# A change to a kernel

A Trainium2 kernel in raw Bass. Each change is traced through the code before it is run; then its result is given, and at the end why.

## The inputs

From the reference program:

~~~python
kernel_name = 'mk_decoder_preln_d1_seqx_r2_0d7545'
~~~

The reference program's inputs, by name, type and shape:

~~~text
x: float32 [16, 256, 512]
ctx_1024: float32 [16, 256, 512]
fside_BxSxS2_0: float32 [16, 256, 256]
L0_attn_Wr: float32 [1024, 512]
L0_attn_br: float32 [1024]
L0_attn_Wk: float32 [1024, 512]
L0_attn_bk: float32 [1024]
L0_attn_Wv: float32 [1024, 512]
L0_attn_bv: float32 [1024]
L0_attn_Wo: float32 [512, 1024]
L0_attn_bo: float32 [512]
L0_attn_time_decay: float32 [1024]
L0_attn_U: float32 [1024]
L0_xattn_Wq: float32 [512, 512]
L0_xattn_bq: float32 [512]
L0_xattn_Wk: float32 [512, 512]
L0_xattn_bk: float32 [512]
L0_xattn_Wv: float32 [512, 512]
L0_xattn_bv: float32 [512]
L0_xattn_Wo: float32 [512, 512]
L0_xattn_bo: float32 [512]
L0_ffn_W_r: float32 [512, 512]
L0_ffn_W_k: float32 [512, 512]
L0_ffn_W_v: float32 [512, 512]
L0_ffn_mu_r: float32 [512]
L0_ffn_mu_k: float32 [512]
~~~

## The kernel

This version passes the check below. Parts that the changes do not touch are left out, as marked.

~~~python
import math
from contextlib import ExitStack
import concourse.bass as bass
from concourse import mybir
F32 = mybir.dt.float32
F32R = mybir.dt.float32r
ALU = mybir.AluOpType
ACT = mybir.ActivationFunctionType
AX = mybir.AxisListType
P = 128
B, T, C = 16, 256, 512
BT = 2
# ... lines 13 to 15 left out
KC = C // P
H = 1024
HC = H // P
# ... lines 19 to 26 left out
def wait(eng, sem, value):
    if not isinstance(value, int) or value > 0:
        eng.wait_ge(sem, value)
def over_tiles(eng, body, tail=1):
# ... lines 31 to 35 left out
def is_first(i):
    return isinstance(i, int) and i == 0
def is_last(i):
    return isinstance(i, int) and i == NT - 1
def tile_of(dram, i):
    if isinstance(i, int):
        return dram[i * BT:(i + 1) * BT].rearrange("b (h p) c -> p (b h) c", p=P)
    return dram[bass.ds(i * BT, BT)].rearrange("b (h p) c -> p (b h) c", p=P)
def three(pe, out, pairs, before=None):
# ... lines 45 to 52 left out
def fold(pe, sh, a, b, banks, chunks, before=None):
    for e in chunks:
# ... lines 55 to 57 left out
        for j in (1, 0, 3, 2):
            if e == 0 and before:
                before(j)
            cols = slice(j * P, (j + 1) * P)
# ... lines 62 to 66 left out
class Shared:
    def __init__(self, nc, ctx):
        def sb(name, shape):
            return ctx.enter_context(nc.sbuf_tensor(name, shape, F32))
# ... lines 71 to 85 left out
        self.id_sb = sb("ident_sb", [P, P])
        self.xin, self.xres = sb("xin", [P, SUB, C]), sb("xres", [P, SUB, C])
        self.bcol = sb("bcol", [P, 3, KC])
        self.out_row = sb("out_row", [P, C])
        self.mu_sb = sb("mu_sb", [P, 2, KC])
        self.stats, self.mv = sb("stats", [P, SUB, 6]), sb("mv", [P, SUB, 2])
        self.rstd, self.half, self.eps = sb("rstd", [P, SUB]), sb("half", [P, SUB]), sb("eps", [P, SUB])
# ... lines 93 to 95 left out
        self.fold_hi = {m: self.slot(f"b_{m}_hi", F32R, j) for m, j in (("wq", 12), ("wk", 13), ("wv", 10), ("wo", 11))}
        self.fold_lo = {m: self.slot(f"b_{m}_lo", F32R, 2 * j) for j, m in enumerate(("wq", "wk", "wv", "wo"))}
        self.fold_high, self.wq_rest, self.wk_rest, self.fold_done, self.bias_left = (
            ctx.enter_context(nc.semaphore(n)) for n in ("fold_high", "wq_rest", "wk_rest", "fold_done", "bias_left"))
        self.qb = sb("qb", [P, KC])
        self.k_or_row = sb("k_or_row", [P, BT * (T + 2)])
        self.rk_row = self.k_or_row[:, 0:C]
        self.bqk = sb("bqk", [P, 1])
        self.bwide = self.slot("bwide", F32, 8)
# ... lines 105 to 108 left out
        self.x2_in = ctx.enter_context(nc.semaphore("x2_in"))
    def slot(self, name, dt, j, n=1):
        return self.nc.alloc_sbuf_tensor_at(name, [P, n * KC, C], dt,
                                             offset=self.slot_base + j * KC * C * 4)
def attention_pass(nc, sh, x, w_kvr, wo_t, cols, bo_b, trem, scanmask, ident, x1, cross):
    with ExitStack() as ctx:
        def sb(name, shape, dt=F32):
            return ctx.enter_context(nc.sbuf_tensor("a_" + name, shape, dt))
        def sem(name):
            return ctx.enter_context(nc.semaphore("a_" + name))
# ... lines 119 to 125 stand in the diff
        xt_lo = (sh.slot("a_xt_lo", F32R, 13), sb("xu_lo", [P, KC, N], F32R))
        bo_sb, trem_sb, mask_sb = sb("bo", [P, C]), sb("trem", [P, T]), sb("mask", [P, BT * (T + 1)])
        col = sb("col", [P, 5, HC])
        nbr, buk, negw = (sb(n, [P, HC]) for n in ("nbr", "buk", "negw"))
        shift, nmr = sb("shift", [P, 1]), sb("nmr", [P, SUB])
        eu, euv, yy = (sb(n, [P, BT, T]) for n in ("eu", "euv", "yy"))
        ee, ss, sv = (sb(n, [P, BT * (T + 1)]) for n in ("ee", "ss", "sv"))
        y_hi, y_lo = sb("y_hi", [P, 2, N], F32R), sb("y_lo", [P, 2, N], F32R)
# ... lines 134 to 136 left out
        flat = lambda a: a[:, :, :].rearrange("p b t -> p (b t)")
        ps = {m: sh.bank[j][:, :].rearrange("p (b t) -> p b t", b=BT) for j, m in enumerate(WM)}
        work, acc = sh.bank[3], sh.bank[4:]
        work3 = work[:, :].rearrange("p (b t) -> p b t", b=BT)
        def turn_bank(i, k):
# ... lines 142 to 148 stand in the diff
        mixed = {m: sem("mixed_" + m) for m in WM}
        edge_k, edge_v = sem("edge_k"), sem("edge_v")
        eu_exp, e_exp, r_exp, ln_done, rc_done, yhi_done, xhi_done, whi_done, normed = (
            sem(n) for n in ("eu_exp", "e_exp", "r_exp", "ln_done", "rc_done", "yhi_done", "xhi_done", "whi_done",
                             "normed"))
        arg_done, eu_clip, e_clip, ev_done, euv_done, s_scan, sv_scan, t_done, d_done, q_done, rd_done, y_done = (
            sem(n) for n in ("arg_done", "eu_clip", "e_clip", "ev_done", "euv_done", "s_scan", "sv_scan", "t_done",
                             "d_done", "q_done", "rd_done", "y_done"))
        xlo_done, st_done, mv_done, res_done, setup = (
            sem(n) for n in ("xlo_done", "st_done", "mv_done", "res_done", "setup"))
        bwide_done, dots_done = sem("bwide_done"), sem("dots_done")
        b_done, a_done, ylo_done, veps_done, nmean_done, rstd_made, rstd_done, bo_added, consts_set = (
# ... lines 161 to 174 stand in the diff
                body(i, 1)
                body(i + 1, 0)
            body(NT - 1, 1)
        block = ctx.enter_context(nc.Block())
        @block.sync
# ... lines 180 to 198 stand in the diff
                sp.wait_ge(res_done, i * SUB)
                sp.dma_start(tile_of(x1, i - 1), xres[:, :, :]).then_inc(stored, 16)
                sp.wait_ge(stored, i * 16)
                sp.dma_start(xres[:, :, :], tile_of(x, i)).then_inc(res_in, 16)
            for i in (NT - 1, NT):
                sp.wait_ge(res_done, i * SUB)
                sp.dma_start(tile_of(x1, i - 1), xres[:, :, :]).then_inc(stored, 16)
                if i < NT:
                    sp.wait_ge(stored, i * 16)
                    sp.dma_start(xres[:, :, :], tile_of(x, i)).then_inc(res_in, 16)
                    for m in WM:
                        sp.wait_ge(proj[m], i * HC + KC)
                    for m in ("wq", "wk", "wv", "wo"):
                        sp.dma_start(sh.fold_raw[m][:, :, :], cross[m]).then_inc(sh.fold_in, 16)
                    sp.wait_ge(turned, NT * KC)
                    sp.dma_start(xin[:, :, :], tile_of(x1, 0)).then_inc(sh.x1_in, 16)
# ... lines 215 to 217 left out
        def _(pe):
            te = nc.tensor
            def turn(i, k):
                wait(pe, normed, i * SUB + SUB)
                if not is_first(i):
                    wait(pe, xlo_done, i * KC + k)
                    wait(pe, y_done, (i - 1) * HC + 3 + k)
                for s in range(SUB):
                    last = te.transpose(turn_bank(i, k)[:, s * P:(s + 1) * P], xin[:, s, k * P:(k + 1) * P],
                                        id_sb[:, :])
                last.then_inc(turned, 1)
# ... lines 229 to 231 left out
            def project(m, i, par, c):
                g = i * HC + c
                def split(k):
                    wait(pe, xlo_done, i * KC + k + 1)
                if is_first(i):
                    pe.wait_ge(wlo_done[m], c + 1)
                wait(pe, {"k": arg_done, "v": ev_done, "r": d_done}[m], g)
                three(te, flat(ps[m]), [operands(m, par, c, k) for k in range(KC)],
                      split if c == 0 and m == "k" else None).then_inc(proj[m], 1)
            def output(i, c):
                g = i * HC + c
                if is_first(i):
                    pe.wait_ge(wlo_done["o"], c + 1)
# ... lines 245 to 262 left out
            raw = sh.fold_raw
            pe.wait_ge(consts_in, 16 * NCONST)
            for k in range(KC):
                turn(0, k)
            def body(i, par):
                for c in range(HC):
# ... lines 269 to 272 left out
                    if is_last(i) and c == HC - 1:
# ... lines 274 to 276 left out
                        bias_product(sh.bank[0][:, :], lambda e: wide(2, e),
                                     lambda e: raw["wk"][:, e, :]).then_inc(sh.bias_folded, 1)
                    if c >= LAG:
                        output(i, c - LAG)
                    elif not is_first(i):
                        output(i - 1, HC + c - LAG)
            in_pairs(pe, body)
            pe.wait_ge(ev_done, LAST)
            bias_product(sh.bank[1][:, :], lambda e: wide(0, e),
                         lambda e: raw["wq"][:, e, :]).then_inc(sh.bias_folded, 1)
            output(NT - 1, HC - 2)
            pe.wait_ge(dots_done, 1 + KC)
            one = mask_sb[:, 1:2]
            te.matmul(sh.bank[0][:, 0:1], wide(3, 0), one, start=True, stop=True).then_inc(sh.bias_folded, 1)
            pe.wait_ge(d_done, LAST)
            bias_product(sh.bank[2][:, :], lambda e: wide(1, e),
                         lambda e: raw["wo"][:, e, :]).then_inc(sh.bias_folded, 1)
# ... lines 294 to 298 left out
            fold(te, sh, "wq", "wk", sh.bank, (0,), bank_left)
            output(NT - 1, HC - 1)
            fold(te, sh, "wq", "wk", sh.bank, range(1, KC)).then_inc(sh.fold_done, 1)
        @block.scalar
        def _(act):
# ... lines 304 to 311 stand in the diff
                sc.activation(xin[:, s, :], xin[:, s, :], ACT.Identity, bias=nmr[:, s:s + 1],
                              scale=rstd[:, s:s + 1]).then_inc(normed, 1)
            def xt_high(i, par, k):
                wait(act, turned, i * KC + k + 1)
                if not is_first(i):
                    wait(act, proj["r"], (i - 1) * HC)
                sc.activation(xt_hi[par][:, k, :], turn_bank(i, k)[:, :], ACT.Copy).then_inc(xhi_done, 1)
            def leave(m, g):
# ... lines 320 to 328 left out
                sc.activation(u3[:, :, 1:], ps[m][:, :, :], ACT.Copy, scale=MIX[m]).then_inc(left[m], 1)
            def edge(m, g, done):
                act.wait_ge(mixed[m], g + 1)
                sc.activation(ps[m][:, :, T - 1:T], u3[:, :, T - 1:T], ACT.Copy).then_inc(done, 1)
            def exp_u(g, c):
# ... lines 334 to 336 left out
                sc.activation(eu[:, :, :], ps["k"][:, :, :], ACT.Exp, bias=buk[:, c:c + 1]).then_inc(eu_exp, 1)
            def exp_e(g, c):
                act.wait_ge(arg_done, g + 1)
                sc.activation(ee3[:, :, 1:], ee3[:, :, 1:], ACT.Exp, bias=col[:, 1, c:c + 1]).then_inc(e_exp, 1)
            def exp_r(g, c):
                act.wait_ge(mixed["r"], g + 1)
                sc.activation(ps["r"][:, :, 0:T - 1], ps["r"][:, :, 0:T - 1], ACT.Exp, bias=nbr[:, c:c + 1],
                              scale=-1.0).then_inc(r_exp, 1)
                sc.activation(ps["r"][:, :, T - 1:T], u3[:, :, T - 1:T], ACT.Exp, bias=nbr[:, c:c + 1],
                              scale=-1.0).then_inc(r_exp, 1)
            def log_d(g, evicted):
# ... lines 348 to 350 left out
                sc.activation(work3[:, :, :], ss3[:, :, 0:T], ACT.Ln, scale=2.0 ** -LN_SHIFT).then_inc(ln_done, 1)
            def first_reciprocal(g):
                act.wait_ge(ln_done, g + 1)
                sc.activation(work3[:, :, :], work3[:, :, :], ACT.Exp, scale=-1.0,
                              bias=shift[:, 0:1]).then_inc(rc_done, 1)
            def y_high(g, c):
                act.wait_ge(y_done, g + 1)
                wait(act, wo_done, g - 1)
                sc.activation(y_hi[:, c % 2, :], flat(yy), ACT.Copy).then_inc(yhi_done, 1)
            for s in range(SUB):
                normalise(0, s)
            for n in range(4):
# ... lines 363 to 368 stand in the diff
                for c in range(HC):
# ... lines 370 to 378 stand in the diff
                    edge("k", g, edge_k)
                    exp_u(g, c)
                    leave("v", g)
                    exp_e(g, c)
                    if back:
# ... lines 384 to 389 stand in the diff
                    exp_r(g, c)
                    k = c - 3
                    if 0 <= k < KC and ahead:
                        xt_high(i + 1, 1 - par, k)
                        log_d(g, (i + 1) * KC + k + 1)
                    else:
                        log_d(g, 0)
            def fold_split_high(e, a, b):
                for m in (a, b):
                    sc.activation(sh.fold_hi[m][:, e, :], sh.fold_raw[m][:, e, :], ACT.Copy).then_inc(sh.fold_high, 1)
# ... lines 400 to 404 left out
            y_high(LAST - 1, HC - 1)
            act.wait_ge(proj["r"], LAST)
            for e in range(KC):
                fold_split_high(e, "wv", "wo")
        @block.vector
        def _(dve):
# ... lines 411 to 417 stand in the diff
                ve.tensor_tensor(xt_lo[par][:, k, :], turn_bank(i, k)[:, :], xt_hi[par][:, k, :].bitcast(F32),
                                 ALU.subtract).then_inc(xlo_done, 1)
            def mix(m, g):
                dve.wait_ge(left[m], g + 1)
                ve.scalar_tensor_tensor(out=ps[m][:, :, 0:T - 1], in0=ps[m][:, :, 1:T], scalar=1.0 - MIX[m],
                                        in1=u3[:, :, 0:T - 1], op0=ALU.mult, op1=ALU.add).then_inc(mixed[m], 1)
            def decayed(g, c):
                dve.wait_ge(eu_exp, g + 1)
                ve.scalar_tensor_tensor(out=ee3[:, :, 1:],
                                        in0=trem_sb[:, :].unsqueeze(1).to_broadcast([P, BT, T]),
# ... lines 428 to 433 left out
            def scan_e(g):
                dve.wait_ge(e_clip, g + 1)
                ve.tensor_tensor_scan(ss[:, :], mask_sb[:, :], ee[:, :], 0.0, ALU.mult, ALU.add).then_inc(s_scan, 1)
            def weigh(g, c):
                dve.wait_ge(edge_v, g + 1)
                wait(dve, a_done, g)
                ve.scalar_tensor_tensor(out=euv[:, :, :], in0=ps["v"][:, :, :], scalar=col[:, 2, c:c + 1],
                                        in1=eu[:, :, :], op0=ALU.add, op1=ALU.mult).then_inc(euv_done, 1)
                dve.wait_ge(s_scan, g + 1)
                ve.scalar_tensor_tensor(out=ee3[:, :, 1:], in0=ps["v"][:, :, :], scalar=col[:, 2, c:c + 1],
                                        in1=ee3[:, :, 1:], op0=ALU.add, op1=ALU.mult).then_inc(ev_done, 1)
            def scan_ev(g):
                dve.wait_ge(ev_done, g + 1)
                ve.tensor_tensor_scan(sv[:, :], mask_sb[:, :], ee[:, :], 0.0, ALU.mult, ALU.add).then_inc(sv_scan, 1)
# ... lines 448 to 466 left out
            def statistics(i, s):
                if is_first(i):
                    dve.wait_ge(x0_in[s], 16)
                elif s == 0:
                    dve.wait_ge(x_in, i * 16)
                ve.bn_stats(stats[:, s, :], xin[:, s, :]).then_inc(st_done, 1)
# ... lines 473 to 475 left out
            def residual(i, subs):
                if 0 in subs:
                    wait(dve, wo_done, i * HC + HC)
                    wait(dve, bo_added, i + 1)
                for s in subs:
                    ve.tensor_tensor(xres[:, s, :], xres[:, s, :], acc[s][:, :], ALU.subtract).then_inc(res_done, 1)
# ... lines 482 to 484 left out
                statistics(0, s)
            dve.wait_ge(st_done, SUB)
            aggregate(0)
            dve.wait_ge(consts_in, 16 * NCONST)
            ve.tensor_scalar(nbr[:, :], col[:, 0, :], -1.0, None, ALU.mult).then_inc(setup, 1)
            ve.tensor_tensor(buk[:, :], col[:, 1, :], col[:, 4, :], ALU.add).then_inc(setup, 1)
# ... lines 491 to 496 stand in the diff
                dve.wait_ge(proj["v"], (NT - 1) * HC + KC)
                for j, b in enumerate((1, 2, 0)):
                    ve.tensor_copy(sh.bwide[:, j, :].rearrange("p (k r) -> p k r", k=KC),
                                   sh.bcol[:, b, :].unsqueeze(2).to_broadcast([P, KC, P])
                                   ).then_inc(bwide_done, 1)
                ve.tensor_tensor_reduce(out=sh.bwide[:, 3, C - KC:], in0=sh.bcol[:, 0, :],
# ... lines 503 to 505 left out
                ve.tensor_copy(sh.bwide[:, 3, 0:P], sh.bqk[:, 0:1].to_broadcast([P, P])
                               ).then_inc(bwide_done, 1)
            def body(i, par):
                for c in range(HC):
# ... lines 510 to 518 stand in the diff
                    decayed(g, c)
                    if back:
# ... lines 521 to 528 stand in the diff
                    weigh(g, c)
                    mix("r", g)
                    scan_ev(g)
                    one_plus(g)
# ... lines 533 to 538 stand in the diff
                    if c == 1:
                        if ahead:
                            dve.wait_ge(st_done, (i + 1) * SUB + SUB)
                        if not is_first(i):
                            residual(i - 1, (0, 1))
                        if ahead:
                            aggregate(i + 1)
                    if is_last(i) and c == HC - 2:
# ... lines 547 to 553 left out
            for c in range(KC):
                dve.wait_ge(dots_done, c + 1)
                ve.tensor_tensor_reduce(out=sh.bwide[:, 3, P:2 * P], in0=sh.bank[0][:, c * P:(c + 1) * P],
                                        in1=id_sb[:, :], scale=1.0, scalar=0.0, op0=ALU.mult, op1=ALU.add,
# ... lines 558 to 575 left out
        def _(pool):
            gp = nc.gpsimd
            def rstd_of(i):
                wait(pool, mv_done, i * SUB + SUB)
                wait(pool, normed, i * SUB)
                gp.tensor_tensor(rstd[:, :], mv[:, :, 1], eps[:, :], ALU.add).then_inc(veps_done, 1)
                gp.tensor_scalar(nmr[:, :], mv[:, :, 0], -1.0, None, ALU.mult).then_inc(nmean_done, 1)
                pool.wait_ge(veps_done, i + 1)
                gp.tensor_tensor(rstd[:, :], rstd[:, :], half[:, :], ALU.pow).then_inc(rstd_made, 1)
                pool.wait_ge(nmean_done, i + 1)
                pool.wait_ge(rstd_made, i + 1)
# ... lines 587 to 593 stand in the diff
                pool.wait_ge(s_scan, g + 1)
                gp.tensor_tensor(ss3[:, :, 0:T], ss3[:, :, 0:T], eu[:, :, :], ALU.add).then_inc(b_done, 1)
            def above(g):
                pool.wait_ge(euv_done, g + 1)
                pool.wait_ge(sv_scan, g + 1)
                gp.tensor_tensor(sv3[:, :, 0:T], sv3[:, :, 0:T], euv[:, :, :], ALU.add).then_inc(a_done, 1)
            def y_rest(g, c):
                pool.wait_ge(yhi_done, g + 1)
                gp.tensor_tensor(y_lo[:, c % 2, :], flat(yy), y_hi[:, c % 2, :].bitcast(F32),
                                 ALU.subtract).then_inc(ylo_done, 1)
            def add_bias(i, subs):
                if 0 in subs:
                    pool.wait_ge(res_in, i * 16 + 16)
                for s in subs:
                    last = gp.tensor_tensor(xres[:, s, :], xres[:, s, :], bo_sb[:, :], ALU.add)
                if SUB - 1 in subs:
                    last.then_inc(bo_added, 1)
            gp.memset(half[:, :], -0.5).then_inc(consts_set, 1)
            gp.memset(shift[:, :], -LN_SHIFT * math.log(2.0)).then_inc(consts_set, 1)
            gp.memset(eps[:, :], LN_EPS).then_inc(consts_set, 1)
            pool.wait_ge(consts_set, 3)
# ... lines 615 to 633 stand in the diff
                        add_bias(i, (c - HC + SUB,))
                if is_first(i):
                    add_bias(i, range(SUB))
            def fold_split_rest(m, e):
                pool.wait_ge(sh.fold_high, 2 * KC * (m == "wo") + 2 * e + 2)
                gp.tensor_tensor(sh.fold_lo[m][:, e, :], sh.fold_raw[m][:, e, :], sh.fold_hi[m][:, e, :].bitcast(F32),
# ... lines 640 to 643 left out
            y_rest(LAST - 1, HC - 1)
# ... lines 645 to 647 left out
            for e in range(KC):
                fold_split_rest("wo", e)
def cross_pass(nc, sh, x1, ctx_in, ctx_t, fside, x2, ffn):
    with ExitStack() as ctx:
        def sb(name, shape, dt=F32):
            return ctx.enter_context(nc.sbuf_tensor("b_" + name, shape, dt))
        def sem(name):
            return ctx.enter_context(nc.semaphore("b_" + name))
        SCALE = 1.0 / math.sqrt(32.0)
        m_hi, m_lo, l_hi, l_lo, xt_hi, xt_lo = (
            sh.slot("b_" + n, F32R, j) for n, j in (("m_hi", 1), ("m_lo", 3), ("l_hi", 5), ("l_lo", 7),
                                                    ("xt_hi", 10), ("xt_lo", 11)))
        ct, cx = sh.slot("b_ct", F32, 8), sh.slot("b_cx", F32, 9)
        out_row, id_sb, xin, xres, stats, mv, rstd, half, eps = (
            sh.out_row, sh.id_sb, sh.xin, sh.xres, sh.stats, sh.mv, sh.rstd, sh.half, sh.eps)
        qb, rk_row, bqk = sh.qb, sh.rk_row, sh.bqk
        row_product = sb("row_product", [P, C])
        q_hi, q_lo = sh.slot("b_q_hi", F32R, 12), sh.slot("b_q_lo", F32R, 13)
        ct_hi, ct_lo = sb("ct_hi", [P, KC, N], F32R), sb("ct_lo", [P, KC, N], F32R)
# ... lines 667 to 673 left out
        x_in, res_in, cx_in, ct_in, fs_in = (sem(n) for n in ("x_in", "res_in", "cx_in", "ct_in", "fs_in"))
        stored = sh.x2_stored
        fold_done, fold_left = sh.fold_done, sem("fold_left")
        turned, q_proj, sc_done, pt_done, pc_done, out_done = (
            sem(n) for n in ("turned", "q_proj", "sc_done", "pt_done", "pc_done", "out_done"))
        xhi_done, qhi_done, exp_done, pthi_done, pchi_done, cxhi_done, cthi_done, mlhi_done = (
            sem(n) for n in ("xhi_done", "qhi_done", "exp_done", "pthi_done", "pchi_done", "cxhi_done", "cthi_done",
                             "mlhi_done"))
        xlo_done, qlo_done, sc_left, mx_done, nb_done, rinv_done, ptlo_done, pclo_done, res_done = (
            sem(n) for n in ("xlo_done", "qlo_done", "sc_left", "mx_done", "nb_done", "rinv_done", "ptlo_done",
                             "pclo_done", "res_done"))
        st_done, mv_done, normed, rq_made, rq_moved = (
            sem(n) for n in ("st_done", "mv_done", "normed", "rq_made", "rq_moved"))
        veps_done, rstd_done, bo_added, cxlo_done, ctlo_done = (
            sem(n) for n in ("veps_done", "rstd_done", "bo_added", "cxlo_done", "ctlo_done"))
        fwhi_done = sem("fwhi_done")
# ... lines 690 to 704 left out
        def _(sp):
            sp.dma_start(ct[:, :, :], ct_view(0)).then_inc(ct_in, 16)
            sp.dma_start(fs[:, :, :], fs_view(0)).then_inc(fs_in, 16)
            sp.dma_start(cx[:, :, :], tile_of(ctx_in, 0)).then_inc(cx_in, 16)
            sp.wait_ge(sh.x1_stored, 16 * NT)
            sp.dma_start(xres[:, :, :], tile_of(x1, 0)).then_inc(res_in, 16)
            sp.wait_ge(turned, KC)
            sp.wait_ge(rq_made, SUB)
            sp.dma_start(xin[:, :, :], tile_of(x1, 1)).then_inc(x_in, 16)
            sp.wait_ge(turned, 2 * KC)
            sp.wait_ge(rq_made, 2 * SUB)
            sp.dma_start(xin[:, :, :], tile_of(x1, 2)).then_inc(x_in, 16)
# ... lines 717 to 722 left out
            def body(i):
                more = not is_last(i)
                if more:
                    sp.wait_ge(cxlo_done, (i + 1) * SUB)
                    sp.dma_start(cx[:, :, :], tile_of(ctx_in, i + 1)).then_inc(cx_in, 16)
                    sp.wait_ge(sc_left, i * SUB + SUB)
                    sp.dma_start(fs[:, :, :], fs_view(i + 1)).then_inc(fs_in, 16)
                if not isinstance(i, int) or i <= NT - 3:
# ... lines 731 to 733 left out
                    sp.wait_ge(turned, i * KC + 3 * KC)
                    if isinstance(i, int) and i == NT - 3:
                        sp.dma_start(xin[:, :, :], tile_of(x2, 0)).then_inc(sh.x2_in, 16)
                    else:
                        sp.dma_start(xin[:, :, :], tile_of(x1, i + 3)).then_inc(x_in, 16)
                if is_last(i):
                    sp.wait_ge(sh.ffn_turned, KC)
                    sp.dma_start(xin[:, :, :], tile_of(x2, 1)).then_inc(sh.x2_in, 16)
                sp.wait_ge(res_done, i * SUB + SUB)
                sp.dma_start(tile_of(x2, i), xres[:, :, :]).then_inc(stored, 16)
                if more:
                    sp.wait_ge(stored, i * 16 + 16)
                    sp.dma_start(xres[:, :, :], tile_of(x1, i + 1)).then_inc(res_in, 16)
            over_tiles(sp, body, 3)
        @block.tensor
        def _(pe):
# ... lines 750 to 752 left out
            def turn(i, k):
# ... lines 754 to 764 left out
                last.then_inc(turned, 1)
# ... lines 766 to 781 left out
            def query(i, c):
                early = isinstance(i, int) and i < 2
                def split(k):
# ... lines 785 to 793 left out
                three(te, bank[c % 2][:, :],
                      [((cut(m_hi, k, c), cut(m_lo, k, c)), (xt_hi[:, k, :], xt_lo[:, k, :]))
                       for k in range(KC)], split if c == 0 and early else None).then_inc(q_proj, 1)
            def scores(i, s):
                def split(k):
# ... lines 799 to 810 left out
                three(te, bank[s][:, 0:T],
                      [((cut(q_hi, k, s), cut(q_lo, k, s)), (ct_hi[:, k, keys], ct_lo[:, k, keys]))
                       for k in range(KC)], split if s == 0 and is_first(i) else None).then_inc(sc_done, 1)
# ... lines 814 to 856 left out
            fold(te, sh, "wv", "wo", acc, (KC - 1,)).then_inc(fold_done, 1)
# ... lines 858 to 893 left out
        def _(act):
            sc = nc.scalar
            def x_high(i, k):
                wait(act, turned, i * KC + k + 1)
                sc.activation(xt_hi[:, k, :], turn_bank(i, k)[:, :], ACT.Copy).then_inc(xhi_done, 1)
            def q_high(i, c):
                wait(act, q_proj, i * KC + c + 1)
                sc.activation(q_hi[:, c, :], bank[c % 2][:, :], ACT.Identity, bias=qb[:, c:c + 1]).then_inc(qhi_done, 1)
            def context_high(i, k):
                wait(act, ct_in, i * 16 + 16)
                wait(act, sc_done, i * SUB)
                sc.activation(ct_hi[:, k, :], ct[:, k, :], ACT.Copy).then_inc(cthi_done, 1)
            def context_high2(i, s):
                wait(act, cx_in, i * 16 + 16)
                wait(act, pc_done, i * KC)
                sc.activation(cx_hi[:, s, :], cx[:, s, :], ACT.Copy).then_inc(cxhi_done, 1)
            def ffn_high(m, k):
# ... lines 911 to 913 left out
                sc.activation(ffn_slots(m)[0][:, k, :], ffn_slots(m)[1][:, k, :], ACT.Copy).then_inc(fwhi_done, 1)
# ... lines 915 to 920 left out
            def probs_high(i, b):
                wait(act, pt_done, i * BT + b + 1)
                sc.activation(pt_hi[:, b, :], bank[2 + b][:, :], ACT.Copy).then_inc(pthi_done, 1)
            def pc_high(i, c):
                wait(act, pc_done, i * KC + c + 1)
                sc.activation(pc_hi[:, c, :], bank[c % 2][:, :], ACT.Copy).then_inc(pchi_done, 1)
            def leave_ffn(k):
# ... lines 928 to 930 left out
                sc.activation(sh.xt[:, k, :, 1:], bank[2 + k % 2][:, :].rearrange("p (b t) -> p b t", b=BT),
                              ACT.Copy).then_inc(sh.xt_left, 1)
            def mixed_high_ffn(k):
                act.wait_ge(sh.r_mixed, k + 1)
                act.wait_ge(sc_done, NT * SUB)
                sc.activation(sh.mr_hi[:, k, :], sh.mixed["r"][:, k, :], ACT.Copy).then_inc(sh.r_high, 1)
            def fold_high(n):
                act.wait_ge(fold_done, n // KC + 1)
                dst = (m_hi, l_hi)[n // KC][:, n % KC, :]
                sc.activation(dst, sh.bank[n][:, :], ACT.Copy).then_inc(mlhi_done, 1)
# ... lines 941 to 992 left out
        def _(dve):
            ve = nc.vector
            def rest(out, src, high, done):
                ve.tensor_tensor(out, src, high.bitcast(F32), ALU.subtract).then_inc(done, 1)
# ... lines 997 to 1028 left out
            def residual(i):
# ... lines 1030 to 1032 left out
                for s in range(SUB):
                    ve.scalar_tensor_tensor(out=xres[:, s, :], in0=acc[s][:, :], scalar=rinv[:, s:s + 1],
                                            in1=xres[:, s, :], op0=ALU.mult, op1=ALU.add).then_inc(res_done, 1)
            def statistics(i, subs=range(SUB)):
# ... lines 1037 to 1042 left out
                else:
                    wait(dve, x_in, i * 16)
                for s in subs:
                    ve.bn_stats(stats[:, s, :], xin[:, s, :]).then_inc(st_done, 1)
# ... lines 1047 to 1155 left out
            for s in range(SUB):
                ve.bn_stats(stats[:, s, :], xin[:, s, :]).then_inc(sh.ffn_stats, 1)
        @block.gpsimd
        def _(pool):
            gp = nc.gpsimd
            def rstd_of(i):
                wait(pool, mv_done, i * SUB + SUB)
                wait(pool, normed, i * SUB)
                gp.tensor_tensor(rstd[:, :], mv[:, :, 1], eps[:, :], ALU.add).then_inc(veps_done, 1)
                wait(pool, veps_done, i + 1)
                gp.tensor_tensor(rstd[:, :], rstd[:, :], half[:, :], ALU.pow).then_inc(rstd_done, 1)
# ... lines 1167 to 1180 left out
            def add_bias(i):
                wait(pool, res_in, i * 16 + 16)
# ... lines 1183 to 1194 left out
            def body(i):
# ... lines 1196 to 1200 left out
                if not is_last(i):
                    for s in range(SUB):
                        context_rest2(i + 1, s)
                    if isinstance(i, int) and i == NT - TAIL:
# ... lines 1205 to 1209 left out
                        gp.memset(sh.xt[:, :, :, 0:1], 0.0).then_inc(sh.margin, 1)
            over_tiles(pool, body, TAIL)
def ffn_pass(nc, sh, x2, x3):
    with ExitStack() as ctx:
        def sb(name, shape, dt=F32):
            return ctx.enter_context(nc.sbuf_tensor("c_" + name, shape, dt))
        def sem(name):
            return ctx.enter_context(nc.semaphore("c_" + name))
        WM = "rkv"
        w_hi, w_lo = sh.ffn_hi, sh.ffn_lo
        mu_sb, id_sb, xin, xres, stats, mv, rstd, half, eps = (
# ... lines 1221 to 1229 left out
        x_in, res_in, stored = sh.x2_in, sem("res_in"), sem("stored")
        turned, r_proj, k_proj, v_done = sh.ffn_turned, sh.r_proj, sem("k_proj"), sem("v_done")
        xt_left = sh.xt_left
        e_exp, ln_done, rc_done, relu_done, square_done, khi_done, klo_done = (
            sem(n) for n in ("e_exp", "ln_done", "rc_done", "relu_done", "square_done", "khi_done", "klo_done"))
        diffed = sh.diffed
        mix_done = {"r": sh.r_mixed, "k": sem("mix_done_k")}
        mhi_done = {"r": sh.r_high, "k": sem("mhi_done_k")}
        mlo_done = {"r": sh.r_rest, "k": sem("mlo_done_k")}
        capped, rd_done, newton, gated, res_done, odd_res = (
            sem(n) for n in ("capped", "rd_done", "newton", "gated", "res_done", "odd_res"))
        st_done = sh.ffn_stats
        mv_done, normed, veps_done, rstd_done = (sem(n) for n in ("mv_done", "normed", "veps_done", "rstd_done"))
# ... lines 1243 to 1245 left out
        def _(sp):
            sp.wait_ge(sh.x2_stored, 16 * NT)
            sp.dma_start(xres[:, :, :], tile_of(x2, 0)).then_inc(res_in, 16)
            def body(i):
                if not isinstance(i, int) or i < NT - TAIL:
                    sp.wait_ge(turned, i * KC + 2 * KC)
                    sp.dma_start(xin[:, :, :], tile_of(x2, i + 2)).then_inc(x_in, 16)
                if is_last(i):
                    for s in range(SUB):
# ... lines 1255 to 1258 left out
                        sp.dma_start(tile_of(x3, i)[:, s:s + 1, :], xres[:, s:s + 1, :]).then_inc(stored, 16)
                    sp.wait_ge(stored, (NT - 1 + SUB) * 16)
                else:
                    sp.wait_ge(res_done, i * SUB + SUB)
                    sp.dma_start(tile_of(x3, i), xres[:, :, :]).then_inc(stored, 16)
                    sp.wait_ge(stored, i * 16 + 16)
                    sp.dma_start(xres[:, :, :], tile_of(x2, i + 1)).then_inc(res_in, 16)
            over_tiles(sp, body, TAIL)
        @block.tensor
        def _(pe):
# ... lines 1269 to 1271 left out
            def turn(i, k):
# ... lines 1273 to 1277 left out
                last.then_inc(turned, 1)
# ... lines 1279 to 1288 left out
            def key(i, c):
                def split(k):
# ... lines 1291 to 1295 left out
                three(te, bank[c % 2][:, :],
                      [((cut(w_hi["k"], k, c), cut(w_lo["k"], k, c)), (m_hi["k"][:, k, :], m_lo["k"][:, k, :]))
                       for k in range(KC)], split if c == 0 else None).then_inc(k_proj, 1)
# ... lines 1299 to 1326 left out
        def _(act):
            sc = nc.scalar
            def leave(i, k):
                wait(act, turned, i * KC + k + 1)
                for m in "rk":
                    wait(act, mix_done[m], (i - 1) * KC + k + 1)
                sc.activation(xt[:, k, :, 1:], seqs(bank[2 + k % 2][:, :]), ACT.Copy).then_inc(xt_left, 1)
            def mixed_high(m, i, k):
# ... lines 1335 to 1337 left out
                sc.activation(m_hi[m][:, k, :], mixed[m][:, k, :], ACT.Copy).then_inc(mhi_done[m], 1)
            def exp_r(i, s):
                wait(act, capped, i * SUB + s + 1)
                sc.activation(gate[:, s, :], gate[:, s, :], ACT.Exp, scale=-1.0).then_inc(e_exp, 1)
            def first_reciprocal(i, s):
                wait(act, e_exp, i * SUB + s + 1)
                wait(act, res_done, (i - 1) * SUB + s + 1)
                sc.activation(grec[:, s, :], gate[:, s, :], ACT.Ln, bias=1.0).then_inc(ln_done, 1)
                wait(act, ln_done, i * SUB + s + 1)
                sc.activation(grec[:, s, :], grec[:, s, :], ACT.Exp, scale=-1.0).then_inc(rc_done, 1)
            def relu_square(i, c):
# ... lines 1349 to 1351 left out
                sc.activation(ka[:, c % 2, :], bank[c % 2][:, :], ACT.Relu).then_inc(relu_done, 1)
                wait(act, relu_done, g + 1)
                sc.activation(ka[:, c % 2, :], ka[:, c % 2, :], ACT.Square).then_inc(square_done, 1)
# ... lines 1355 to 1357 left out
                sc.activation(k_hi[:, c, :], ka[:, c % 2, :], ACT.Copy).then_inc(khi_done, 1)
# ... lines 1359 to 1463 left out
        def _(pool):
            gp = nc.gpsimd
# ... lines 1466 to 1504 left out
        sh = Shared(nc, ctx)
# ... lines 1506 to 1556 left out
~~~

## The check

Each version is built for the chip and then run in the instruction-level simulator with its race detector on. The run must end, and the outputs must be finite and agree with the reference within bounds. A version can fail by a data race, a semaphore race, a deadlock, NaN or inf, wrong values, a read of memory that it has not written, or a refusal by the build. The simulator fills memory that was never written with NaN and refuses most reads of bytes that still belong to an earlier tile.

## Change 1, to the kernel above

~~~diff
--- before.py
+++ after.py
@@ -119,7 +119,12 @@
         WM = "kvr"
         w_hi = {m: sh.slot(f"a_w{m}_hi", F32R, 2 * j, 2) for j, m in enumerate(WM)}
         w_lo = {m: sh.slot(f"a_w{m}_lo", F32R, 6 + 2 * j, 2) for j, m in enumerate(WM)}
-        wo_hi, wo_lo = sb("wo_hi", [P, HC, C], F32R), sb("wo_lo", [P, HC, C], F32R)
+        w_raw = {m: sh.slot(f"a_w{m}_raw", F32, 6 + 2 * j, 2) for j, m in enumerate(WM)}
+        wo_base = -(-nc.sbuf_base // 32) * 32
+        sb("wo", [P, 2, HC, C])
+        wo_hi = nc.alloc_sbuf_tensor_at("a_wo_hi", [P, HC, C], F32R, offset=wo_base)
+        wo_lo = nc.alloc_sbuf_tensor_at("a_wo_lo", [P, HC, C], F32R, offset=wo_base + HC * C * 4)
+        wo_raw = nc.alloc_sbuf_tensor_at("a_wo_raw", [P, HC, C], F32, offset=wo_base + HC * C * 4)
         xin, xres, id_sb, stats, mv, rstd, half, eps = (
             sh.xin, sh.xres, sh.id_sb, sh.stats, sh.mv, sh.rstd, sh.half, sh.eps)
         xt_hi = (sh.slot("a_xt_hi", F32R, 12), sb("xu_hi", [P, KC, N], F32R))
@@ -142,7 +147,9 @@
             return acc[k] if is_first(i) else work
         consts_in, x_in, res_in, stored = sem("consts_in"), sem("x_in"), sem("res_in"), sh.x1_stored
         x0_in = [sem(f"x0_in{s}") for s in range(SUB)]
-        stage_in = [sem(f"stage_in{j}") for j in range(4)]
+        first_in = [sem(f"first_in{j}") for j in range(4)]
+        chunk_in = [sem(f"chunk_in{c}") for c in range(HC)]
+        bo_in = sem("bo_in")
         proj = {m: sem("proj_" + m) for m in WM}
         wo_done, turned = sem("wo_done"), sem("turned")
         left = {m: sem("left_" + m) for m in WM}
@@ -161,14 +168,22 @@
             sem(n) for n in ("b_done", "a_done", "ylo_done", "veps_done", "nmean_done", "rstd_made", "rstd_done",
                              "bo_added", "consts_set"))
         wlo_done = {m: sem("wlo_done_" + m) for m in "kvro"}
-        NCONST = 5
-        STAGED = 4 * HC
+        NCONST = 4
+        AHEAD = 2
         LAST = NT * HC
         def piece(n):
             c, m = divmod(n, 4)
             if m == 3:
                 return wo_t[c], wo_hi[:, c, :], wo_lo[:, c, :]
             return w_kvr[WM[m]][c], w_hi[WM[m]][:, c, :], w_lo[WM[m]][:, c, :]
+        def raw(n):
+            c, m = divmod(n, 4)
+            return (wo_raw if m == 3 else w_raw[WM[m]])[:, c, :]
+        def wait_piece(eng, n):
+            if n < 4:
+                eng.wait_ge(first_in[n], 16)
+            else:
+                eng.wait_ge(chunk_in[n // 4], 64)
         def in_pairs(eng, body):
             body(0, 0)
             with eng.Fori(1, NT - 1, 2) as i:
@@ -180,19 +195,17 @@
         def _(sp):
             for s in range(SUB):
                 sp.dma_start(xin[:, s:s + 1, :], tile_of(x, 0)[:, s:s + 1, :]).then_inc(x0_in[s], 16)
-            for dst, src in ((col[:, :, :], cols), (trem_sb[:, :], trem), (mask_sb[:, :], scanmask),
-                             (id_sb[:, :], ident), (bo_sb[:, :], bo_b)):
+            for dst, src in ((id_sb[:, :], ident), (col[:, :, :], cols), (trem_sb[:, :], trem),
+                             (mask_sb[:, :], scanmask)):
                 sp.dma_start(dst, src).then_inc(consts_in, 16)
-            for n in range(STAGED):
-                if n >= 4:
-                    sp.wait_ge(wlo_done["kvro"[n % 4]], n // 4)
-                sp.dma_start(xres[:, n % 4, :], piece(n)[0]).then_inc(stage_in[n % 4], 16)
-                if n == 7:
-                    sp.wait_ge(turned, KC)
-                    sp.dma_start(xin[:, :, :], tile_of(x, 1)).then_inc(x_in, 16)
-            for m in "kvro":
-                sp.wait_ge(wlo_done[m], HC)
+            for n in range(4):
+                sp.dma_start(raw(n), piece(n)[0]).then_inc(first_in[n], 16)
+            for n in range(4, 4 * HC):
+                sp.dma_start(raw(n), piece(n)[0]).then_inc(chunk_in[n // 4], 16)
+            sp.dma_start(bo_sb[:, :], bo_b).then_inc(bo_in, 16)
             sp.dma_start(xres[:, :, :], tile_of(x, 0)).then_inc(res_in, 16)
+            sp.wait_ge(turned, KC)
+            sp.dma_start(xin[:, :, :], tile_of(x, 1)).then_inc(x_in, 16)
             with sp.Fori(1, NT - 1) as i:
                 sp.wait_ge(turned, i * KC + KC)
                 sp.dma_start(xin[:, :, :], tile_of(x, i + 1)).then_inc(x_in, 16)
@@ -304,8 +317,8 @@
             sc = nc.scalar
             sc.preload_act_table_set(TABLES)
             def split_high(n):
-                act.wait_ge(stage_in[n % 4], 16 * (n // 4 + 1))
-                sc.activation(piece(n)[1], xres[:, n % 4, :], ACT.Copy).then_inc(whi_done, 1)
+                wait_piece(act, n)
+                sc.activation(piece(n)[1], raw(n), ACT.Copy).then_inc(whi_done, 1)
             def normalise(i, s):
                 if s == 0:
                     act.wait_ge(rstd_done, i + 1)
@@ -363,6 +376,8 @@
                 split_high(n)
             for k in range(KC):
                 xt_high(0, 0, k)
+            for n in range(4, 4 * AHEAD):
+                split_high(n)
             act.wait_ge(setup, 4)
             act.wait_ge(consts_set, 3)
             def body(i, par):
@@ -370,9 +385,6 @@
                     g = i * HC + c
                     back = c > 0 or not is_first(i)
                     ahead = not is_last(i)
-                    if is_first(i) and c < HC - 1:
-                        for m in range(4):
-                            split_high(4 * (c + 1) + m)
                     leave("k", g)
                     if back:
                         first_reciprocal(g - 1)
@@ -384,6 +396,9 @@
                         y_high(g - 1, (c - 1) % HC)
                     edge("v", g, edge_v)
                     leave("r", g)
+                    if is_first(i) and c < HC - AHEAD:
+                        for m in range(4):
+                            split_high(4 * (c + AHEAD) + m)
                     if c == 2 and ahead:
                         for s in range(SUB):
                             normalise(i + 1, s)
@@ -411,7 +426,7 @@
             ve = nc.vector
             def split_rest(n):
                 dve.wait_ge(whi_done, n + 1)
-                ve.tensor_tensor(piece(n)[2], xres[:, n % 4, :], piece(n)[1].bitcast(F32),
+                ve.tensor_tensor(piece(n)[2], raw(n), piece(n)[1].bitcast(F32),
                                  ALU.subtract).then_inc(wlo_done["kvro"[n % 4]], 1)
             def xt_rest(i, par, k):
                 wait(dve, xhi_done, i * KC + k + 1)
@@ -491,6 +506,7 @@
             ve.tensor_scalar(negw[:, :], col[:, 3, :], 0.0, -1.0, ALU.max, ALU.mult).then_inc(setup, 1)
             for k in range(KC):
                 xt_rest(0, 0, k)
+            split_rest(4)
             dve.wait_ge(setup, 4)
             def wide_biases():
                 dve.wait_ge(sh.bias_in, 32)
@@ -510,9 +526,6 @@
                     g = i * HC + c
                     back = c > 0 or not is_first(i)
                     ahead = not is_last(i)
-                    split = is_first(i) and c < HC - 1
-                    if split:
-                        split_rest(4 * (c + 1))
                     mix("k", g)
                     if back:
                         quotient(g - 1)
@@ -521,8 +534,6 @@
                         refine(g - 1)
                     if c == 2 and not is_first(i):
                         residual(i - 1, (2, 3))
-                    if split:
-                        split_rest(4 * (c + 1) + 3)
                     mix("v", g)
                     clip(g)
                     scan_e(g)
@@ -533,6 +544,8 @@
                     if 3 <= c < 3 + KC and ahead:
                         xt_rest(i + 1, 1 - par, c - 3)
                     denominator(g)
+                    if is_first(i) and c < HC - AHEAD:
+                        split_rest(4 * (c + AHEAD))
                     if c < 2 and ahead:
                         statistics(i + 1, 2 * c)
                         statistics(i + 1, 2 * c + 1)
@@ -587,7 +600,7 @@
                 gp.tensor_tensor(nmr[:, :], nmr[:, :], rstd[:, :], ALU.mult).then_inc(rstd_done, 1)
             def split_rest(n):
                 pool.wait_ge(whi_done, n + 1)
-                gp.tensor_tensor(piece(n)[2], xres[:, n % 4, :], piece(n)[1].bitcast(F32),
+                gp.tensor_tensor(piece(n)[2], raw(n), piece(n)[1].bitcast(F32),
                                  ALU.subtract).then_inc(wlo_done["kvro"[n % 4]], 1)
             def below(g):
                 pool.wait_ge(eu_clip, g + 1)
@@ -615,19 +628,19 @@
             rstd_of(0)
             for n in range(4):
                 split_rest(n)
-            pool.wait_ge(consts_in, 16 * NCONST)
+            for n in range(5, 4 * AHEAD):
+                split_rest(n)
+            pool.wait_ge(bo_in, 16)
             def body(i, par):
                 for c in range(HC):
                     g = i * HC + c
-                    split = is_first(i) and c < HC - 1
-                    if split:
-                        split_rest(4 * (c + 1) + 1)
                     below(g)
                     above(g)
                     if c > 0 or not is_first(i):
                         y_rest(g - 1, (c - 1) % HC)
-                    if split:
-                        split_rest(4 * (c + 1) + 2)
+                    if is_first(i) and c < HC - AHEAD:
+                        for m in range(1, 4):
+                            split_rest(4 * (c + AHEAD) + m)
                     if c == 1 and not is_last(i):
                         rstd_of(i + 1)
                     if c >= HC - SUB and not is_first(i):
~~~

### Trace

1. Hunks in order.
- Tensors: `w_raw` (F32) is laid at slots 6+2j, the slots of `w_lo`. `wo` becomes one [P,2,HC,C] block, with `wo_hi` at its start and `wo_lo` and `wo_raw` both at +16384 bytes.
- Semaphores: `stage_in` (4) goes. `first_in` (4), `chunk_in` (8) and `bo_in` come.
- Constants: NCONST 5 to 4, AHEAD = 2, new `raw(n)` and `wait_piece`.
- Sync queue: weights load straight into `raw(n)`. The staging waits on `wlo_done` go, `xres` loads at once, and tile 1 of `xin` loads after `turned`.
- Scalar: `split_high` reads `raw(n)`. Pieces 4..7 precede the body, and later chunks run two ahead, after `leave("r", g)`.
- Vector: `split_rest` reads `raw(n)`. It takes piece 4 before the body, then 4*(c+2).
- GpSimd: pieces 0..3, then 5..7, then 4*(c+2)+1..3. It waits on `bo_in`.

2. Space. The old `wo_hi` and `wo_lo` took 2 × 8·512·4 = 32768 bytes per partition. The new block is 2·8·512·4 = 32768 bytes. `wo_base` rounds `nc.sbuf_base` up to 32 before the block is allocated, and the `wo_lo` view ends at base+32768, the end of the block if the allocator rounds the same way. Its rounding is not printed. Slots: hi pieces 0..5, lo/raw 6..11, xt 12 and 13, with no new overlap beyond raw/lo.

3. Is the in-place subtraction ordered? Piece n is written by DMA into raw. `wait_piece` waits 16 on its own `first_in[n]`, or 64 on `chunk_in[n // 4]`, which is exactly four DMAs of 16. The Trainium skill's DMA page says only the full count means the data has landed, and these are full counts. Scalar then reads raw and raises `whi_done`. `split_rest(n)` waits `whi_done` ≥ n+1, which Scalar alone increments in the order n = 0..31, and overwrites the same addresses element for element with the difference. The DMA, the read of raw and the write of lo are chained.

4. Constants. `consts_in` now has four DMAs and its waiters use 16*4 = 64, a total. `bo_sb` is read in `add_bias` on GpSimd, after `pool.wait_ge(bo_in, 16)`. GpSimd's printed instructions read no other constant, so dropping its `consts_in` wait leaves nothing exposed there.

5. `xres` and `xin`. Nothing stages in `xres` now, so tile 0 may land at once. `add_bias` waits `res_in` 16. `xin` tile 1 waits `turned` ≥ 4, meaning all tile-0 transposes, which followed `normalise` and statistics. Those reads close.

6. Is there a deadlock? Sync issues all weight loads before its first wait. Scalar's `split_high(8..11)` at c=0 follows `leave("r", 0)`, which needs only chunk 0 products. PE needs piece 8 at c=2. GpSimd at c=0 does `below`, `above`, then pieces 9..11, and `above(0)` needs `sv_scan`, which Vector reaches from chunk 0. The last split is at c=5, for chunk 7. No cycle shows.

7. Removed block: which waits left with it? Two forms went: `sp.wait_ge(wlo_done["kvro"[n % 4]], n // 4)` before loading piece n, and the four waits on `wlo_done[m]` ≥ HC before `xres`. The former made load 4 wait for `wlo_done["k"]` ≥ 1, that is, for piece 0's remainder. It thus ordered remainder 4 after remainder 0 through `stage_in`, `split_high(4)` and `whi_done`. Is that order still carried by something else?

8. Who increments `wlo_done["k"]`? Piece 0 on GpSimd (`for n in range(4): split_rest(n)`), and pieces 4, 8, ..., 28 on Vector (`split_rest(4)`, then `split_rest(4 * (c + AHEAD))`). Two engines share one counter. Indices v, r and o (1..3, 5..7, and so on) are all on GpSimd and come from one queue.

9. Is GpSimd's increment for piece 0 ordered before Vector's for piece 4? Vector reaches `split_rest(4)` after `xt_rest(0,0,k)` for k = 0..3, and waits `whi_done` ≥ 5.
- `whi_done` 5 comes from Scalar's `split_high(4)`, which waits only `chunk_in[1]` ≥ 64 and follows `xt_high(0,0,k)`.
- `chunk_in[1]` comes from loads issued with no wait.
- `xhi_done` comes from `turned`, from `normed`, from `rstd_done` of `rstd_of(0)`. On GpSimd `rstd_of(0)` stands before `split_rest(0)`, so that chain says nothing about piece 0's remainder.
- Vector's `setup` waits are on its own increments, and `consts_in` is DMA.
No path leads from GpSimd's `split_rest(0)` to Vector's `split_rest(4)`. The architecture page of the skill says engines run in parallel and meet only through semaphores.

10. The wait that suffers. PE's `project("k", 0, 0, 0)` does `pe.wait_ge(wlo_done[m], c + 1)`, that is `wlo_done["k"]` ≥ 1. Either piece 0's increment from GpSimd or piece 4's from Vector can satisfy it. If Vector is first, PE reads `w_lo["k"][:, 0, :]` while it still holds raw weights or is half written. At c = 1, ≥ 2 needs both, and from c = 2 on Vector's own order serves. So c = 0 is the exposed wait.

11. Does another PE wait close it? `split` waits on `xlo_done`, which is Vector's `xt_rest`, before `split_rest(4)` and independent of GpSimd's split. `arg_done` at g = 0 is no wait. Nothing printed closes it. In ordinary timing GpSimd's piece 0 probably finishes early, since `whi_done` 1 precedes the transposes, so values may still be right; the order remains unproven to a race detector.

12. Remaining place: the semaphore count grows by 9. The printed attention semaphores come to about 74, against the 256 on the core, of which some are reserved, so the growth is small.

13. Weighing. Memory aliasing, constants and progress close. The fault is the shared `wlo_done["k"]`, whose two producers lost their ordering with the staging wait; it stands on every schedule as an unordered pair of increments. The implied data race on `w_lo["k"]` chunk 0 follows from that same wait and ranks second. The forecast is a semaphore race at PE's first `wlo_done["k"]` wait.

Verdict before the run: it fails with a semaphore race (chance of passing: 8 in 100).

### Result

The version failed with a semaphore race.

~~~text
SemaphoreRace: DVE (I-3491) increments semaphore 193:a_wlo_done_k from 1 to 2 and is not ordered after PE (I-220)'s wait for it >= 1, which can be met by Pool (I-4836) (incremented it to 1) and also by this update: on hardware the wait may pass after either.
~~~

## Trying a fix

Steps 8 to 10 found this fault: Pool (I-4836) is piece 0, DVE (I-3491) is `split_rest(4)`, and PE (I-220) waits for `a_wlo_done_k` >= 1. Vector must wait for piece 0's increment before making its own; from there its queue orders the later ones.

~~~diff
--- before.py
+++ after.py
@@ -507,4 +507,5 @@
             for k in range(KC):
                 xt_rest(0, 0, k)
+            dve.wait_ge(wlo_done["k"], 1)
             split_rest(4)
             dve.wait_ge(setup, 4)
~~~

Piece 4's increment now comes after piece 0's, the one that the PE wait counts, so only Pool can meet that wait. Pieces 8 to 28 follow in Vector's queue. Pool's `split_rest(0)` needs `rstd_of(0)` and `whi_done` >= 1, neither of which needs the new wait, so no cycle appears. The remaining risk is a hidden fault in left-out lines or in the new `wo` placement; it looks small. Chance of passing: 88 in 100.

The patched version stopped with an error in the simulator.

~~~text
RuntimeError: Attempt to wait on semaphore #195 c_mv_done but uncleared and last updated by a_wlo_done_r
~~~

### A second try, on top of the first

The first fault is gone; another that it hid now shows. `c_mv_done` has number 195, which `a_wlo_done_r` used uncleared. With `a_wlo_done_k` at 193, the printed order puts the attention semaphores at 123 to 196. If numbers are likely taken upward to 255 before freed ones return, newest first, the cross pass's 40 printed ones take 197 to 236. The last pass gets 19; its 20th is 196 and its 21st, `c_mv_done`, 195, exactly as reported. The change set this off: `stage_in` held 4, while `first_in`, `chunk_in` and `bo_in` hold 13. The last pass needs at least 24 and formerly had 28. The repair must return all nine numbers. Four load semaphores, each waited for only at its full total, do so without restoring staging.

~~~diff
--- before.py
+++ after.py
@@ -148,7 +148,7 @@
         consts_in, x_in, res_in, stored = sem("consts_in"), sem("x_in"), sem("res_in"), sh.x1_stored
         x0_in = [sem(f"x0_in{s}") for s in range(SUB)]
-        first_in = [sem(f"first_in{j}") for j in range(4)]
-        chunk_in = [sem(f"chunk_in{c}") for c in range(HC)]
-        bo_in = sem("bo_in")
+        load_in = [sem(f"load_in{j}") for j in range(4)]
+        GROUP = (0, 1, 2, 2, 2, 3, 3, 3)
+        LOADS = (4, 5, 12, 12)
         proj = {m: sem("proj_" + m) for m in WM}
         wo_done, turned = sem("wo_done"), sem("turned")
@@ -181,8 +181,6 @@
             return (wo_raw if m == 3 else w_raw[WM[m]])[:, c, :]
         def wait_piece(eng, n):
-            if n < 4:
-                eng.wait_ge(first_in[n], 16)
-            else:
-                eng.wait_ge(chunk_in[n // 4], 64)
+            j = GROUP[n // 4]
+            eng.wait_ge(load_in[j], 16 * LOADS[j])
         def in_pairs(eng, body):
             body(0, 0)
@@ -199,9 +197,8 @@
                              (mask_sb[:, :], scanmask)):
                 sp.dma_start(dst, src).then_inc(consts_in, 16)
-            for n in range(4):
-                sp.dma_start(raw(n), piece(n)[0]).then_inc(first_in[n], 16)
-            for n in range(4, 4 * HC):
-                sp.dma_start(raw(n), piece(n)[0]).then_inc(chunk_in[n // 4], 16)
-            sp.dma_start(bo_sb[:, :], bo_b).then_inc(bo_in, 16)
+            for n in range(4 * HC):
+                sp.dma_start(raw(n), piece(n)[0]).then_inc(load_in[GROUP[n // 4]], 16)
+                if n == 7:
+                    sp.dma_start(bo_sb[:, :], bo_b).then_inc(load_in[1], 16)
             sp.dma_start(xres[:, :, :], tile_of(x, 0)).then_inc(res_in, 16)
             sp.wait_ge(turned, KC)
@@ -632,5 +629,5 @@
             for n in range(5, 4 * AHEAD):
                 split_rest(n)
-            pool.wait_ge(bo_in, 16)
+            pool.wait_ge(load_in[1], 16 * LOADS[1])
             def body(i, par):
                 for c in range(HC):
~~~

The attention pass drops from 74 semaphores to its former 65, so the last pass should again find numbers that no earlier pass used. The group totals are 64, 80, 192 and 192; every waiter asks for the full total, so no increment is left uncounted. All weight loads are still issued without a wait, hence no cycle. The numbering rule is inferred from the message, and a further hidden race in later passes remains possible. Chance of passing: 87 in 100.

The patched version passed the check.

The run confirms the two patches together; neither numbering nor `GROUP` was tested alone, nor was a chip used. They cure both faults. "Must return all nine numbers" is false: on the try's count five would do, unless left-out lines make more; the numbering order is inferred. Given up are per-piece and per-chunk waits: piece 0 waits for four loads, chunk 2 for chunk 4's. `chunk_in[0]` had been made but never used.

## Why change 1 failed

The first rule is the message's: a wait must not be meetable by different unordered increments. An increment that the wait does not count is safe when it is ordered after the wait or after the increments that the wait counted. Before the change, `sp.wait_ge(wlo_done["kvro"[n % 4]], n // 4)` held the load of piece 4 until piece 0's remainder was counted.

The second rule comes from the second run: a semaphore that starts with an earlier pass's uncleared count cannot be waited on. The three passes free their semaphores on leaving their `ExitStack`, so a pass that makes more of them can push a later pass onto used numbers. By the inferred numbering, the smaller count of `stage_in` had kept the last pass clear of that.

A chip could be harmed by the first fault, by the code: PE released by piece 4 may read `w_lo["k"]` chunk 0, which shares bytes with raw weights, before the subtraction. Wrong values were not run.

The trace in hindsight. The forecast was right for the first fault. Steps 7 to 10 decided it.

Step 12 weighed the growth by nine against 256 for the attention pass alone. The sum over all three passes matters, since freed numbers come back uncleared, and the second run stopped on that.

Step 11 is false in "`whi_done` 1 precedes the transposes". Scalar's `split_high(0)` comes after `normalise`, and PE's transposes wait on `normed`, not on `whi_done`; what it precedes is `xt_high` on Scalar's queue. The finding does not depend on it.

Step 10's "≥ 2 needs both" needs a path that it does not name, since Vector's pieces 4 and 8 also make 2. Piece 8 on Vector follows `mix("v", g)` at c = 0, which waits on `left["v"]`. If `leave` waits on `proj["v"]` in its left-out lines, that is after PE's wait for `wlo_done["v"]` ≥ 1, which is met by piece 1, behind piece 0 on GpSimd's queue.

Step 13's second fault, the race on chunk 0 of `w_lo["k"]`, is absent from the patched version, where Vector waits for piece 0 before piece 4, so that PE's wait for 1 can be met by piece 0 alone.

To carry over. When a change removes a wait that throttled loads, check each counter raised by two engines: the removed wait may have been the only thing ordering their increments, so that a low-threshold wait can now be met by the wrong one. When it adds semaphores, count them over all passes, not over one.
